# A change to a kernel

A Trainium2 kernel in Tile for eight cores. Each change is traced through the code before it is run; then its result is given, and at the end why.

## The inputs

From the reference program:

~~~python
kernel_name = 'mk_metaformer_d2_conv_nchw128_f904db'
~~~

The reference program's inputs, by name, type and shape, before any split over the cores:

~~~text
x: bfloat16 [32, 128, 32, 32]
L0_conv_gamma: bfloat16 [128]
L0_conv_beta: bfloat16 [128]
L0_conv_w_in: bfloat16 [256, 128]
L0_conv_b_in: bfloat16 [256]
L0_conv_w_ih: bfloat16 [512, 256]
L0_conv_b_ih: bfloat16 [512]
L0_conv_w_hh: bfloat16 [512, 512]
L0_conv_b_hh: bfloat16 [512]
L0_conv_w_out: bfloat16 [128, 512]
L0_conv_b_out: bfloat16 [128]
L0_ffn_router_w: bfloat16 [128, 8]
L0_ffn_router_b: bfloat16 [8]
L0_ffn_expert_w: bfloat16 [8, 128, 128]
L0_ffn_expert_b: bfloat16 [8, 128]
L1_conv_kernel: bfloat16 [128, 9, 1, 128]
L1_conv_bias: bfloat16 [128]
L1_ffn_W: bfloat16 [128, 128]
L1_ffn_V: bfloat16 [128, 128]
L1_ffn_gamma: bfloat16 [128]
L1_ffn_beta: bfloat16 [128]
~~~

## The kernel

This version passes the check below.

~~~python
from contextlib import ExitStack
import concourse.bass as bass
from concourse import mybir
from concourse.libnrt import PhysicalAddress, get_dma_mask_from_physical, logical_to_physical_core_id
from concourse.masks import make_identity
F32, F16, BF = mybir.dt.float32, mybir.dt.float16, mybir.dt.bfloat16
I32 = mybir.dt.int32
AF = mybir.ActivationFunctionType
ALU = mybir.AluOpType
AX = mybir.AxisListType
PSUM = bass.MemoryType.PSUM
GROUPS = [list(range(8))]
WARM = 28
WARM1 = 6
WARM_PE = 36
LATE = range(4, 8)
L, NC_ = 64, 64
TOL = 2.0 ** -7
SM = dict(gamma=0, beta=1, b_in=2, b_ih=4, b_hh=8, b_out=12, cb=13, g1=14, b1=15)
def input_shard_spec():
    return {"x": (("core_a", "core_b", "hbm"), None, None, None)}
def kernel(tc, ins, outs):
    nc = tc.nc
    mm, act, dve, pool = nc.tensor.matmul, nc.scalar.activation, nc.vector, nc.gpsimd
    out = outs[0]
    with tc.tile_pool(name="keep", bufs=1) as kp, tc.tile_pool(name="wk", bufs=2) as wk, \
            tc.tile_pool(name="pr", bufs=2, space=PSUM) as pr, tc.tile_pool(name="pw", bufs=4, space=PSUM) as pw:
        rnn_scope = ExitStack()
        rn = rnn_scope.enter_context(tc.tile_pool(name="rnn", bufs=1))
        dr = rnn_scope.enter_context(tc.tile_pool(name="dr", bufs=3, space=bass.MemoryType.DRAM))
        pre_scope = ExitStack()
        pre = pre_scope.enter_context(tc.tile_pool(name="pre", bufs=1))
        wide = [False, 0]
        def ps(long=False):
            if wide[0]:
                if long:
                    return pr.tile([128, 512], F32, name="accA")
                wide[1] += 1
                if wide[1] % 3 == 0:
                    return pr.tile([128, 512], F32, name="accB")
            return pw.tile([128, 512], F32, name="w")
        x_sb = kp.tile([128, 4096], BF, name="x_sb")
        for i in range(4):
            (nc.sync, nc.scalar)[i % 2].dma_start(out=x_sb[:, i * 1024:(i + 1) * 1024], in_=ins["x"][i].rearrange("c h w -> c (h w)"))
        idf = kp.tile([128, 128], F32, name="idf")
        make_identity(nc, idf[:])
        win_r = pre.tile([128, 2, 128], BF, name="win_r")
        nc.sync.dma_start(out=win_r[:], in_=ins["L0_conv_w_in"].rearrange("(m p) k -> p m k", p=128))
        wih_r = pre.tile([128, 4, 256], BF, name="wih_r")
        nc.scalar.dma_start(out=wih_r[:], in_=ins["L0_conv_w_ih"].rearrange("(m p) k -> p m k", p=128))
        wbig = pre.tile([128, 4, 512], BF, name="wbig")
        nc.sync.dma_start(out=wbig[:], in_=ins["L0_conv_w_hh"].rearrange("(m p) k -> p m k", p=128))
        smb = kp.tile([128, 16], BF, name="smb")
        for n_, (key, name, n) in enumerate((
                ("gamma", "L0_conv_gamma", 1), ("beta", "L0_conv_beta", 1), ("b_in", "L0_conv_b_in", 2),
                ("b_ih", "L0_conv_b_ih", 4), ("b_hh", "L0_conv_b_hh", 4), ("b_out", "L0_conv_b_out", 1),
                ("cb", "L1_conv_bias", 1), ("g1", "L1_ffn_gamma", 1), ("b1", "L1_ffn_beta", 1))):
            nc.sync.dma_start(out=smb[:, SM[key]:SM[key] + n], in_=ins[name].rearrange("(j p) -> p j", p=128))
        wout_r = kp.tile([128, 512], BF, name="wout_r")
        nc.sync.dma_start(out=wout_r[:], in_=ins["L0_conv_w_out"][:, :])
        rw = kp.tile([128, 8], BF, name="rw")
        nc.sync.dma_start(out=rw[:], in_=ins["L0_ffn_router_w"][:, :])
        rb1 = kp.tile([1, 8], BF, name="rb1")
        nc.sync.dma_start(out=rb1[:], in_=ins["L0_ffn_router_b"].rearrange("(o e) -> o e", o=1))
        ew = kp.tile([128, 8, 128], BF, name="ew")
        nc.sync.dma_start(out=ew[:], in_=ins["L0_ffn_expert_w"].rearrange("e d c -> d e c"))
        eb = kp.tile([128, 128], BF, name="eb")
        pool.memset(eb[:], 0.0)
        nc.sync.dma_start(out=eb[8:16, :], in_=ins["L0_ffn_expert_b"][:, :])
        ck = kp.tile([128, 9, 128], BF, name="ck")
        nc.sync.dma_start(out=ck[:], in_=ins["L1_conv_kernel"].rearrange("c k o d -> c (k o) d"))
        w1r = kp.tile([128, 128], BF, name="w1r")
        nc.sync.dma_start(out=w1r[:], in_=ins["L1_ffn_W"][:, :])
        v1r = kp.tile([128, 128], BF, name="v1r")
        nc.sync.dma_start(out=v1r[:], in_=ins["L1_ffn_V"][:, :])
        tch = kp.tile([128, 1], F32, name="tch")
        dve.memset(tch[:], 1.0)
        act(tch[:], tch[:], AF.Sqrt)
        one = kp.tile([128, 128], BF, name="one")
        dve.memset(one[:], 1.0)
        onef = kp.tile([128, 1], F32, name="onef")
        dve.memset(onef[:], 1.0)
        avg = kp.tile([128, 1], BF, name="avg")
        dve.memset(avg[:], 1.0 / 128)
        eps6 = kp.tile([128, 1], F32, name="eps6")
        dve.memset(eps6[:], 1e-6)
        nh = kp.tile([128, 32], F32, name="nh")
        dve.memset(nh[:], -0.5)
        idb = kp.tile([128, 128], BF, name="idb")
        idh = kp.tile([128, 128], F16, name="idh")
        cen = kp.tile([128, 128], BF, name="cen")
        dve.tensor_scalar(out=cen[:], in0=idf[:], scalar1=1.0 / 128, scalar2=None, op0=ALU.subtract)
        cenf = kp.tile([128, 128], F32, name="cenf")
        dve.tensor_scalar(out=cenf[:], in0=idf[:], scalar1=1.0 / 128, scalar2=None, op0=ALU.subtract)
        dve.tensor_copy(idb[:], idf[:])
        dve.tensor_copy(idh[:], idf[:])
        rbp = kp.tile([128, 4, 8], F32, name="rbp")
        for e in range(8):
            pool.memset(rbp[:, :, e:e + 1], -1e-6 * e)
        xg = rn.tile([128, 64, 4, 66], F16, name="xg")
        pool.memset(xg[:, :, :, 0:2], 0.0)
        gt = [kp.tile([128, 512], F16, name=f"gt{i}") for i in range(4)]
        for i in range(4):
            pool.memset(gt[i][:], 0.0)
        def center(xs, n, stat_rhs=None):
            pc = ps()
            mm(pc[:, 0:n], lhsT=cen[:], rhs=xs, start=True, stop=True)
            xc = wk.tile([128, 512], F16, name="xc", bufs=4)
            act(xc[:, 0:n], pc[:, 0:n], AF.Copy)
            yield 1
            sq = wk.tile([128, 512], BF, name="sq")
            act(sq[:, 0:n], pc[:, 0:n], AF.Square)
            yield 1
            pl = ps()
            plv = pl[:, 0:64].rearrange("p (j e) -> p j e", j=4)
            for j in range(n // 128):
                if stat_rhs is not None:
                    mm(plv[:, j, 0:8], lhsT=xc[:, j * 128:(j + 1) * 128], rhs=stat_rhs, start=True, stop=True)
                mm(plv[:, j, 8:9], lhsT=sq[:, j * 128:(j + 1) * 128], rhs=avg[:], start=True, stop=True)
            return xc, plv
        def rstd(plv, n, eps, dt):
            v = wk.tile([128, 4], F32, name="v4", bufs=4)
            j = n // 128
            act(v[:, 0:j], plv[:, 0:j, 8], AF.Copy, bias=eps)
            r = wk.tile([128, 4], dt, name="r4" + ("h" if dt == F16 else "f"), bufs=4)
            pool.tensor_tensor(out=r[:, 0:j], in0=v[:, 0:j], in1=nh[:, 0:j], op=ALU.pow)
            return r
        def spread(r, n=512, pr_=None):
            if pr_ is None:
                pr_ = ps()
            for j in range(n // 128):
                mm(pr_[:, j * 128:(j + 1) * 128], lhsT=r[:, j:j + 1].broadcast_to([128, 128]), rhs=idh[:], start=True, stop=True)
            return pr_
        ln0 = rn.tile([128, 64, 64], F16, name="ln0")
        sq0 = pre.tile([128, 8, 512], BF, name="sq0")
        r0 = kp.tile([128, 32], F16, name="r0")
        s0 = kp.tile([128, 32], F32, name="s0")
        bsum = kp.tile([128, 2, 8], F32, name="bsum")
        whh = kp.tile([128, 4, 512], BF, name="whh")
        wih = kp.tile([128, 2, 512], BF, name="wih")
        wou = kp.tile([128, 4, 128], BF, name="wou")
        win = kp.tile([128, 256], F32, name="win")
        wv1 = kp.tile([128, 2, 128], BF, name="wv1")
        w1T, v1T = wv1[:, 0, :], wv1[:, 1, :]
        pl0 = [pr.tile([128, 16], F32, name="accA"), pr.tile([128, 16], F32, name="accB")]
        dm = pr.tile([128, 128], F32, name="accB")
        def warm(k):
            for _ in range(k):
                mm(dm[:], lhsT=one[:], rhs=one[:], start=True, stop=True)
        def win_transpose():
            p = ps()
            for m in range(2):
                mm(p[:, m * 128:(m + 1) * 128], lhsT=win_r[:, m, :], rhs=idb[:], start=True, stop=True)
            dve.tensor_copy(win[:], p[:, 0:256])
        def transpose(w, k):
            p = ps()
            for m in range(4):
                mm(p[:, m * 128:(m + 1) * 128], lhsT=w[:, m, k * 128:(k + 1) * 128], rhs=idb[:], start=True, stop=True)
            return p
        def sqrts(h):
            sl = slice(16 * h, 16 * h + 16)
            act(s0[:, sl], pl0[h][:], AF.Sqrt, bias=eps6[:])
            with nc.allow_low_precision("fp16 is enough for a scale"):
                dve.reciprocal(out=r0[:, sl], in_=s0[:, sl])
        def variance(j):
            pc = ps()
            mm(pc[:], lhsT=cen[:], rhs=x_sb[:, j * 512:(j + 1) * 512], start=True, stop=True)
            act(sq0[:, j], pc[:], AF.Square)
        def varsum(j):
            for i in range(4):
                c = 4 * (j % 4) + i
                mm(pl0[j // 4][:, c:c + 1], lhsT=sq0[:, j, i * 128:(i + 1) * 128], rhs=avg[:], start=True, stop=True)
        def scale(j):
            pr_ = spread(r0[:, 4 * j:4 * j + 4])
            dve.scalar_tensor_tensor(out=ln0[:, :, 8 * j:8 * (j + 1)].rearrange("c p k -> c k p"),
                                     in0=pr_[:].rearrange("c (k p) -> c k p", p=64), scalar=1.0,
                                     in1=x_sb[:, j * 512:(j + 1) * 512].rearrange("c (k p) -> c k p", p=64),
                                     op0=ALU.mult, op1=ALU.mult, accum_out=bsum[:, 0, j:j + 1])
        def square(j):
            pc = ps()
            mm(pc[:], lhsT=cen[:], rhs=ln0[:, :, 8 * j:8 * j + 8], start=True, stop=True)
            jq = wk.tile([128, 512], BF, name="jk")
            act(jq[:], pc[:], AF.Square, accum_out=bsum[:, 1, j:j + 1])
        ENG = {mybir.EngineType.PE, mybir.EngineType.Activation, mybir.EngineType.DVE}
        order = ExitStack()
        order.enter_context(tc.manual_schedule(engines=ENG))
        warm(24)
        variance(0)
        variance(1)
        for j in range(2, 8):
            varsum(j - 2)
            variance(j)
            if j == 5:
                win_transpose()
                sqrts(0)
            warm(4)
        scale(0)
        scale(1)
        varsum(6)
        varsum(7)
        sqrts(1)
        for j in range(2, 8):
            scale(j)
            square(j - 2)
        square(6)
        square(7)
        psm = ps()
        mm(psm[:, 0:8], lhsT=cenf[:], rhs=bsum[:, 0, :], start=True, stop=True)
        part0 = kp.tile([128, 2], F32, name="part0")
        dve.tensor_reduce(out=part0[:, 0:1], in_=psm[:, 0:8], axis=AX.X, op=ALU.add)
        dve.tensor_reduce(out=part0[:, 1:2], in_=bsum[:, 1, :], axis=AX.X, op=ALU.add)
        sm = kp.tile([128, 16], F32, name="sm")
        dve.tensor_copy(sm[:], smb[:])
        bg = kp.tile([128, 4], F32, name="bg")
        dve.tensor_tensor(out=bg[:], in0=sm[:, 4:8], in1=sm[:, 8:12], op=ALU.add)
        for k in range(2):
            act(wih[:, k, :], transpose(wih_r, k)[:], AF.Copy)
        for k in range(2):
            act(whh[:, k, :], transpose(wbig, k)[:], AF.Copy)
        pw2 = transpose(wbig, 2)
        warm(24)
        act(tch[:], tch[:], AF.Tanh)
        def allreduce(part, tag, k=2):
            every = kp.tile([128, 8, k], F32, name="every" + tag)
            tot = kp.tile([128, k], F32, name="tot" + tag)
            with tc.collective(replica_groups=GROUPS, shared_outs=[every[:]], sems=1) as cc:
                (recv,) = cc.sems
                inc = cc.remote_dma_broadcast_einops(every[:], part[:], remote_sem=recv, repeat="R p f -> S p R f")
                cc.wait_inc(recv, inc, acquire=[every[:]])
            dve.tensor_reduce(out=tot[:], in_=every[:].rearrange("p r f -> p f r"), axis=AX.X, op=ALU.add)
            return tot
        def bn_affine(s1, s2, g, b, tag, now=None):
            mv = kp.tile([128, 6], F32, name="mv" + tag)
            n = 1.0 / 32768
            dve.scalar_tensor_tensor(out=mv[:, 2:3], in0=s1, scalar=n * n, in1=s1, op0=ALU.mult, op1=ALU.mult)
            dve.scalar_tensor_tensor(out=mv[:, 2:3], in0=s2, scalar=n, in1=mv[:, 2:3], op0=ALU.mult, op1=ALU.subtract)
            dve.tensor_scalar(out=mv[:, 2:3], in0=mv[:, 2:3], scalar1=0.0, scalar2=1e-5, op0=ALU.max, op1=ALU.add)
            pool.tensor_tensor(out=mv[:, 1:2], in0=mv[:, 2:3], in1=nh[:, 0:1], op=ALU.pow)
            if now:
                now(mv[:, 1:2])
            dve.tensor_scalar(out=mv[:, 4:5], in0=s1, scalar1=-n, scalar2=None, op0=ALU.mult)
            dve.tensor_tensor(out=mv[:, 3:4], in0=mv[:, 1:2], in1=g, op=ALU.mult)
            dve.scalar_tensor_tensor(out=mv[:, 5:6], in0=mv[:, 4:5], scalar=mv[:, 3:4], in1=b, op0=ALU.mult, op1=ALU.add)
            return mv[:, 3:4], mv[:, 5:6]
        wg = kp.tile([128, 256], F32, name="wg")
        dve.tensor_scalar(out=wg[:], in0=win[:], scalar1=sm[:, 0:1], scalar2=None, op0=ALU.mult)
        tot0 = allreduce(part0, "0")
        wa = kp.tile([128, 256], F16, name="wa")
        wz = kp.tile([128, 256], F16, name="wz")
        def weights0(r):
            dve.tensor_copy(whh[:, 2, :], pw2[:])
            dve.tensor_scalar(out=wa[:], in0=wg[:], scalar1=r, scalar2=None, op0=ALU.mult)
            pz0 = ps()
            mm(pz0[:, 0:256], lhsT=cen[:], rhs=wa[:], start=True, stop=True)
            act(wz[:, 0:128], pz0[:, 0:128], AF.Copy)
            act(wz[:, 128:256], pz0[:, 128:256], AF.Copy)
        a0, c0 = bn_affine(tot0[:, 0:1], tot0[:, 1:2], sm[:, 0:1], sm[:, 1:2], "0", weights0)
        pb = ps()
        for m in range(2):
            mm(pb[:, m:m + 1], lhsT=win[:, m * 128:(m + 1) * 128], rhs=c0, start=True, stop=True)
        bz = kp.tile([128, 2], F32, name="bz")
        dve.tensor_tensor(out=bz[:], in0=pb[:, 0:2], in1=sm[:, 2:4], op=ALU.add)
        dve.tensor_copy(whh[:, 3, :], transpose(wbig, 3)[:])
        def misc():
            p = ps()
            for k in range(4):
                mm(p[:, k * 128:(k + 1) * 128], lhsT=wout_r[:, k * 128:(k + 1) * 128], rhs=idb[:], start=True, stop=True)
            dve.tensor_copy(wou[:].rearrange("p a b -> p (a b)"), p[:])
            yield 1
            p = ps()
            mm(p[:, 256:384], lhsT=w1r[:], rhs=idb[:], start=True, stop=True)
            mm(p[:, 384:512], lhsT=v1r[:], rhs=idb[:], start=True, stop=True)
            dve.tensor_copy(wv1[:].rearrange("p a b -> p (a b)"), p[:, 256:512])
            yield 1
            prb = ps()
            mm(prb[:, 0:8], lhsT=one[0:1, :], rhs=rb1[:], start=True, stop=True)
            dve.tensor_tensor(out=rbp[:], in0=rbp[:], in1=prb[:, None, 0:8].broadcast_to([128, 4, 8]), op=ALU.add)
            yield 1
            pvv = ps()
            mm(pvv[:, 0:128], lhsT=v1r[:], rhs=v1r[:], start=True, stop=True)
            vab = wk.tile([128, 128], F32, name="vab")
            vrs = kp.tile([128, 1], F32, name="vrs")
            act(vab[:], pvv[:, 0:128], AF.Abs, accum_out=vrs[:])
            dve.tensor_scalar(out=bad[:, 0:1], in0=vrs[:], scalar1=1.21, scalar2=None, op0=ALU.is_gt)
        flg = kp.tile([1, 1], I32, name="flg")
        bad = kp.tile([128, 2], F32, name="bad")
        order.close()
        pre_scope.close()
        rn2 = rnn_scope.enter_context(tc.tile_pool(name="rnn2", bufs=1, reuse_waits="tile"))
        HA = rn2.tile([128, L, 2, NC_], F16, name="HA")
        HB = rn2.tile([128, L, 2, NC_], F16, name="HB")
        t2 = kp.tile([128, L, NC_], F16, name="t2")
        ln = kp.tile([128, L, NC_], F16, name="ln")
        order = ExitStack()
        order.enter_context(tc.manual_schedule(engines=ENG))
        hwA = [kp.tile([128, 2, NC_], F16, name=f"hwA{i}") for i in range(2)]
        hwB = [kp.tile([128, 2, NC_], F16, name=f"hwB{i}") for i in range(2)]
        def gates(p0, np_):
            n = 64 * np_
            inp = wk.tile([128, 2, 512], F16, name="inp")
            for m in range(2):
                pz = ps()
                mm(pz[:, 0:n], lhsT=wz[:, m * 128:(m + 1) * 128], rhs=ln0[:, p0:p0 + np_, :], start=True, stop=True)
                th = wk.tile([128, 512], F32, name="th")
                act(th[:, 0:n], pz[:, 0:n], AF.Tanh, bias=bz[:, m:m + 1])
                dve.scalar_tensor_tensor(out=inp[:, m, 0:n], in0=pz[:, 0:n], scalar=bz[:, m:m + 1], in1=th[:, 0:n],
                                         op0=ALU.add, op1=ALU.subtract)
                yield m + 1
            for m in range(4):
                pg = ps()
                for k in range(2):
                    mm(pg[:, 0:n], lhsT=wih[:, k, m * 128:(m + 1) * 128], rhs=inp[:, k, 0:n], start=k == 0, stop=k == 1)
                dst = xg[:, p0:p0 + np_, m, 2:66]
                src = pg[:, 0:n].rearrange("c (p k) -> c p k", p=np_)
                if m % 2 == 0:
                    act(dst, src, AF.Identity, bias=bg[:, m:m + 1])
                else:
                    dve.tensor_scalar(out=dst, in0=src, scalar1=bg[:, m:m + 1], scalar2=None, op0=ALU.add)
                if m % 2:
                    yield 1
        def step(p, shift, hin, hout):
            o = 1 if shift else 2
            g = xg[:, p, :, o:o + NC_]
            if hin is None:
                act(hout[0], g[:, 0:2, :], AF.Tanh)
                act(hout[1], g[:, 2:4, :], AF.Tanh)
                return
            acc = [pr.tile([128, 2, NC_], F32, name="accA"), pr.tile([128, 2, NC_], F32, name="accB")]
            for s in range(2):
                mm(acc[s][:], lhsT=idh[:], rhs=g[:, 2 * s:2 * s + 2, :], start=True, stop=False, skip_group_check=True)
            def w(k, m, last=False):
                mm(acc[m // 2][:, m % 2, :], lhsT=whh[:, k, m * 128:(m + 1) * 128], rhs=hin[k // 2][:, k % 2, :],
                   start=False, stop=last, skip_group_check=True)
            for k in range(2):
                for m in range(4):
                    w(k, m)
            for s in range(2):
                for k in (2, 3):
                    for m in (2 * s, 2 * s + 1):
                        w(k, m, k == 3)
                act(hout[s], acc[s][:], AF.Tanh)
        def post(p0, np_, by_dma, ig):
            P = slice(p0, p0 + np_)
            n, nj = 64 * np_, np_ // 2
            po = ps()
            for k in range(4):
                h = (HA if k < 2 else HB)[:, P, k % 2, :]
                mm(po[:, 0:n], lhsT=wou[:, k, :], rhs=h, start=k == 0, stop=k == 3)
                if k == 1:
                    yield 1
            t = wk.tile([128, 512], F16, name="t", bufs=4)
            dve.scalar_tensor_tensor(out=t[:, 0:n].rearrange("c (p k) -> c p k", p=np_), in0=po[:, 0:n].rearrange("c (p k) -> c p k", p=np_),
                                     scalar=sm[:, 12:13], in1=x_sb[:].rearrange("c (k p) -> c p k", p=L)[:, P, :],
                                     op0=ALU.add, op1=ALU.add)
            yield 2
            xc, plv = yield from center(t[:, 0:n], n, rw[:])
            rs = rstd(plv, n, 1e-5, F32)
            yield 2
            J = slice(0, nj)
            lg = wk.tile([128, 4, 8], F32, name="lg")
            dve.tensor_tensor(out=lg[:, J], in0=plv[:, J, 0:8], in1=rs[:, J, None].broadcast_to([128, nj, 8]), op=ALU.mult)
            dve.tensor_tensor(out=lg[:, J], in0=lg[:, J], in1=rbp[:, J], op=ALU.add)
            m8 = wk.tile([128, 4, 8], F32, name="m8")
            for j in range(nj):
                dve.max(m8[:, j, :], lg[:, j, :])
            s2 = wk.tile([128, 4, 1], F32, name="s2")
            dve.tensor_tensor(out=s2[:, J], in0=m8[:, J, 0:1], in1=m8[:, J, 1:2], op=ALU.add)
            u = wk.tile([128, 4, 8], F32, name="u")
            dve.scalar_tensor_tensor(out=u[:, J], in0=lg[:, J], scalar=2.0, in1=s2[:, J].broadcast_to([128, nj, 8]), op0=ALU.mult, op1=ALU.subtract)
            mk = wk.tile([128, 4, 8], F32, name="mk")
            dve.tensor_tensor(out=mk[:, J], in0=lg[:, J], in1=m8[:, J, 1:2].broadcast_to([128, nj, 8]), op=ALU.is_ge)
            mr = wk.tile([128, 4, 8], F32, name="mr")
            dve.tensor_tensor(out=mr[:, J], in0=mk[:, J], in1=rs[:, J, None].broadcast_to([128, nj, 8]), op=ALU.mult)
            yield 2
            act(u[:, J], u[:, J], AF.Sigmoid)
            gg = wk.tile([128, 4, 16], F16, name="gg", bufs=3)
            dve.tensor_tensor(out=gg[:, J, 0:8], in0=mr[:, J], in1=u[:, J], op=ALU.mult)
            dve.tensor_tensor(out=gg[:, J, 8:16], in0=mk[:, J], in1=u[:, J], op=ALU.mult)
            yield 2
            g16 = gt[ig]
            pt = ps()
            for j in range(nj):
                mm(pt[0:16, j * 128:(j + 1) * 128], lhsT=gg[:, j, :], rhs=idh[:], start=True, stop=True)
            act(g16[0:16, 0:n], pt[0:16, 0:n], AF.Copy)
            ga = wk.tile([128, 8, 512], F16, name="ga")
            for k, e in enumerate(by_dma):
                (nc.sync, nc.gpsimd)[k % 4 == 3].dma_start(out=ga[:, e, 0:n], in_=g16[e:e + 1, None, 0:n].broadcast_to([1, 128, n]))
            if len(by_dma) == 8:
                yield 4
            pes = [wk.tile([128, 512], F16, name=f"pe{e}") for e in range(8)]
            def experts(py, es, first=False):
                if first:
                    mm(py[:, 0:n], lhsT=eb[:], rhs=g16[:, 0:n], start=True, stop=False)
                for e in es:
                    mm(py[:, 0:n], lhsT=ew[:, e, :], rhs=pes[e][:, 0:n], start=False, stop=e == 7)
            py = None
            for e in range(0, 8, 2):
                pgs = []
                for e_ in (e, e + 1):
                    if e_ in by_dma:
                        g_ = ga[:, e_, 0:n]
                    else:
                        pg = ps()
                        for j in range(nj):
                            mm(pg[:, j * 128:(j + 1) * 128], lhsT=gg[:, j, e_:e_ + 1].broadcast_to([128, 128]), rhs=idh[:],
                               start=True, stop=True)
                        g_ = pg[:, 0:n]
                        if e_ % 2:
                            act(ga[:, e_, 0:n], g_, AF.Copy)
                            g_ = ga[:, e_, 0:n]
                    pgs.append(g_)
                for e_, g_ in zip((e, e + 1), pgs):
                    dve.tensor_tensor(out=pes[e_][:, 0:n], in0=g_, in1=xc[:, 0:n], op=ALU.mult)
                yield 1
                if e == 2:
                    py = ps(True)
                if e >= 2:
                    experts(py, (e - 2, e - 1), e == 2)
            experts(py, (6, 7))
            t2b = t2[:, P, :].rearrange("c p k -> c (p k)")
            dve.tensor_tensor(out=t2b, in0=py[:, 0:n], in1=t[:, 0:n], op=ALU.add)
            yield 2
            xc2, plv2 = yield from center(t2b, n)
            r2 = rstd(plv2, n, 1e-6, F16)
            yield 2
            pr2 = spread(r2, n)
            dve.tensor_tensor(out=ln[:, P, :].rearrange("c p k -> c (p k)"), in0=pr2[:, 0:n], in1=xc2[:, 0:n], op=ALU.mult)
        BLOCKS = {8: (0, 0), 16: (8, 1), 24: (16, 2), 32: (24, 3), 40: (32, 0), 48: (40, 1), 56: (48, 2), 60: (56, 3), 64: (60, 0)}
        slots = {}
        def run(gen, slot, at_most=None):
            slots.setdefault(slot, []).append(gen)
        def flush(slot):
            for gen in slots.pop(slot, ()):
                wait = next(gen, -1)
                if wait != -1:
                    run(gen, slot + (wait or 1))
        def zero_first(h):
            dve.memset(h.rearrange("p a (i k) -> p a i k", k=16)[:, :, :, 0:1], 0.0)
        g = gates(36, 2)
        next(g), next(g)
        warm(16)
        for _ in g:
            pass
        def first():
            for p0, np_, wait in ((38, 2, 0), (40, 4, 1), (44, 4, 2)):
                g = gates(p0, np_)
                next(g), next(g)
                yield wait
                next(g)
                if wait:
                    yield 1
                next(g)
                if p0 != 40:
                    yield 1
        f = first()
        next(f)
        run(f, 0)
        for p0, np_, at in ((48, 8, 6), (56, 8, 10), (0, 8, 14), (8, 8, 18), (16, 8, 23), (24, 8, 28), (32, 4, 34)):
            run(gates(p0, np_), at)
        run(misc(), 15)
        hin = None
        for i in range(WARM):
            hout = (hwA[i % 2][:], hwB[i % 2][:])
            step(L - WARM + i, True, hin, hout)
            hin = hout
            flush(i)
        h0 = (kp.tile([128, 2, NC_], F16, name="h0A"), kp.tile([128, 2, NC_], F16, name="h0B"))
        for s in range(2):
            dve.tensor_copy(h0[s][:], hin[s])
            zero_first(h0[s][:])
        guess = hin
        hin = (h0[0][:], h0[1][:])
        for p_ in range(L):
            hout = (HA[:, p_, :, :], HB[:, p_, :, :])
            step(p_, False, hin, hout)
            hin = hout
            if p_ + 1 in BLOCKS:
                b = BLOCKS[p_ + 1]
                run(post(b[0], p_ + 1 - b[0], range(8) if b[0] < 56 else LATE, b[1]), WARM + p_)
            if p_ < L - 1:
                flush(WARM + p_)
        order.close()
        wide[0] = True
        for i in range(WARM + L - 1, max(slots) + 60):
            flush(i)
        assert not slots
        wide[0] = False
        cbr = kp.tile([128, 128], BF, name="cbr")
        pool.memset(cbr[:], 0.0)
        nc.sync.dma_start(out=cbr[0:1, :], in_=ins["L1_conv_bias"].rearrange("(o c) -> o c", o=1))
        cin = [[kp.tile([128, 2, 40], BF, name=f"cin{g}{i}") for i in range(2)] for g in range(2)]
        for g in range(2):
            for i in range(2):
                pool.memset(cin[g][i][:], 0.0)
        x2 = kp.tile([128, 4, 1024], F16, name="x2")
        wxp = kp.tile([128, 4, 8 + 1024], F16, name="wxp")
        pool.memset(wxp[:, :, 0:8], 0.0)
        TAILS = {3: (0, 4), 7: (4, 4), 11: (8, 4), 15: (12, 4), 19: (16, 4), 23: (20, 4), **{r: (r - 1, 2) for r in (25, 27, 29, 31)}}
        w1s = kp.tile([128, len(TAILS)], F32, name="w1s")
        w2s = kp.tile([128, len(TAILS)], F32, name="w2s")
        def row(a, g, r):
            i = slice(2 * g, 2 * g + 2) if g is not None else slice(0, 4)
            return a[:, 32 * (r % 2):32 * (r % 2) + 32, :].rearrange("c p (i k) -> c i k p", k=16)[:, i, r // 2, :]
        ended = [0]
        xls = []
        def tail(r, nr, ib):
            n, last = 128 * nr, r >= 28
            pc = ps()
            mm(pc[:, 0:n], lhsT=cen[:], rhs=x2[:, :, r * 32:(r + nr) * 32], start=True, stop=True)
            xc = wk.tile([128, 512], F16, name="xc", bufs=4)
            sq = wk.tile([128, 512], BF, name="sq")
            if last:
                act(sq[:, 0:n], pc[:, 0:n], AF.Square)
                dve.tensor_copy(xc[:, 0:n], pc[:, 0:n])
            else:
                act(xc[:, 0:n], pc[:, 0:n], AF.Copy)
                yield 1
                act(sq[:, 0:n], pc[:, 0:n], AF.Square)
            yield 2
            pl = ps()[:, 0:64] if nr == 4 else pc[:, 256:320]
            plv = pl.rearrange("p (j e) -> p j e", j=4)
            for j in range(nr):
                mm(plv[:, j, 8:9], lhsT=sq[:, j * 128:(j + 1) * 128], rhs=avg[:], start=True, stop=True)
            rs = rstd(plv, n, 1e-5, F16)
            yield 3
            pr_ = spread(rs, n, None if nr == 4 else pc)
            yield 1
            xl = wk.tile([128, 512], F16, name="xl", bufs=5)
            xls.append(xl)
            for h in range(0, n, 256):
                dve.tensor_tensor(out=xl[:, h:h + 256], in0=pr_[:, h:h + 256], in1=xc[:, h:h + 256], op=ALU.mult)
                yield 1
            yield 1
            ended[0] += ended[0] > 0
            pq = pr.tile([128, 512], F32, name=("accA", "accB")[ended[0] % 2]) if ended[0] else ps()
            mm(pq[:, 0:n], lhsT=w1T, rhs=xl[:, 0:n], start=True, stop=True)
            wx, pqv = wxp[:, :, 8 + r * 32:8 + (r + nr) * 32], pq[:, 0:n].rearrange("c (i t) -> c i t", i=4)
            if r >= 20:
                dve.tensor_scalar(out=wx, in0=pqv, scalar1=1.0, scalar2=0.0, op0=ALU.mult, op1=ALU.add, accum_out=w1s[:, ib:ib + 1])
            else:
                act(wx, pqv, AF.Copy, accum_out=w1s[:, ib:ib + 1])
            yield 1
            jk = wk.tile([128, 512], BF, name="jk")
            act(jk[:, 0:n], pq[:, 0:n], AF.Square, accum_out=w2s[:, ib:ib + 1])
        def conv():
            with tc.manual_schedule(engines=ENG):
                for g in range(2):
                    dve.tensor_copy(cin[g][0][:, :, 4:36], row(ln, g, 0))
                for r in range(32):
                    pcv = [pr.tile([128, 2, 32], F32, name="accA" if g == 0 else "accB") for g in range(2)]
                    y = wk.tile([128, 4, 32], F16, name="y", bufs=6)
                    for g in range(2):
                        mm(pcv[g][:], lhsT=cbr[:], rhs=one[:, 0:64], start=True, stop=False)
                        for k in range(9):
                            mm(pcv[g][:], lhsT=ck[:, k, :], rhs=cin[g][r % 2][:, :, k:k + 32], start=False, stop=k == 8)
                        if r < 31:
                            dve.scalar_tensor_tensor(out=cin[g][(r + 1) % 2][:, :, 4:36], in0=pcv[g][:], scalar=0.0,
                                                     in1=row(ln, g, r + 1), op0=ALU.max, op1=ALU.add)
                        act(y[:, 2 * g:2 * g + 2, :], pcv[g][:], AF.Relu)
                    pool.tensor_tensor(out=x2[:, :, r * 32:(r + 1) * 32], in0=row(t2, None, r), in1=y[:], op=ALU.add)
                    if r in TAILS:
                        run(tail(*TAILS[r], list(TAILS).index(r)), r + (r < 30) + (r < 28))
                    if r < 31:
                        flush(r)
            ended[0] = 1
            for r in range(31, max(slots) + 20):
                flush(r)
            assert not slots
        slots = {}
        conv()
        df = kp.tile([128, 2, 2, NC_ - 1], F16, name="df")
        vm = kp.tile([128, 1], F32, name="vm")
        for s in range(2):
            dve.tensor_tensor(out=df[:, s], in0=guess[s][:, :, 1:NC_], in1=hin[s][:, :, 0:NC_ - 1], op=ALU.subtract)
        dve.tensor_reduce(out=vm[:], in_=df[:].rearrange("p a b c -> p (a b c)"), axis=AX.X, op=ALU.max, apply_absolute_value=True)
        dve.tensor_scalar(out=bad[:, 1:2], in0=vm[:], scalar1=TOL, scalar2=None, op0=ALU.is_le)
        dve.tensor_scalar(out=bad[:, 1:2], in0=bad[:, 1:2], scalar1=0.5, scalar2=None, op0=ALU.is_lt)
        ys = [kp.tile([128, 128], F16, name=f"ys{i}") for i in range(4)]
        for i in range(4):
            pool.memset(ys[i][:], 0.0)
        yw = [[kp.tile([128, 128], F16, name=f"yw{i}{j}") for j in range(2)] for i in range(4)]
        def vin(i, p, shift):
            o = (0 if shift else 8) + p
            pa = pr.tile([128, 128], F32, name="accA" if i == 0 else "accB") if i < 2 else ps()[:, 0:128]
            mm(pa[:], lhsT=idh[:], rhs=wxp[:, i, o:o + 1017:8], start=True, stop=False)
            return pa
        def vstep(pa, yin, yout):
            mm(pa[:], lhsT=v1T, rhs=yin, start=False, stop=True)
            act(yout, pa[:], AF.Sigmoid)
        def chain(i, ym, outb):
            cur = ys[i][:]
            steps = [(p, True) for p in range(8 - WARM1, 8)] + [(p, False) for p in range(8)]
            pa = vin(i, *steps[0])
            yield
            for n_, (p, shift) in enumerate(steps):
                y = yw[i][p % 2][:] if shift else ym[i][:, p, :]
                vstep(pa, cur, y)
                cur = y
                if p == 7 and shift:
                    dve.memset(cur[:, 0:1], 0.0)
                yield
                if n_ + 1 < len(steps):
                    pa = vin(i, *steps[n_ + 1])
                if not shift:
                    dve.tensor_tensor(out=outb[i][:, p::8], in0=x2[:, i, p::8], in1=cur, op=ALU.add)
                yield
        def norm1(tag):
            part1 = kp.tile([128, 3], F32, name="part1" + tag)
            dve.tensor_reduce(out=part1[:, 0:1], in_=w1s[:], axis=AX.X, op=ALU.add)
            dve.tensor_reduce(out=part1[:, 1:2], in_=w2s[:], axis=AX.X, op=ALU.add)
            dve.tensor_tensor(out=part1[:, 2:3], in0=bad[:, 0:1], in1=bad[:, 1:2], op=ALU.add)
            tot1 = allreduce(part1, "1" + tag, 3)
            a1, c1 = bn_affine(tot1[:, 0:1], tot1[:, 1:2], sm[:, 14:15], sm[:, 15:16], "1" + tag)
            for i in range(4):
                dve.tensor_scalar(out=wxp[:, i, 8:], in0=wxp[:, i, 8:], scalar1=a1, scalar2=c1, op0=ALU.mult, op1=ALU.add)
            return tot1
        dst = out.rearrange("(r i) c h w -> i c r (h w)", i=4)
        rnn_scope.close()
        with tc.tile_pool(name="l1", bufs=1) as l1:
            tot1 = norm1("")
            ym = [l1.tile([128, 8, 128], F16, name=f"ym{i}") for i in range(4)]
            outb = [l1.tile([128, 1024], BF, name=f"outb{i}") for i in range(4)]
            with tc.manual_schedule(engines={mybir.EngineType.PE, mybir.EngineType.Activation}):
                chains = [chain(i, ym, outb) for i in range(4)]
                pd = ps()
                for _ in range(WARM_PE):
                    mm(pd[:, 0:128], lhsT=w1T, rhs=xls[-1][:, 0:128], start=True, stop=True)
                next(chains[0]), next(chains[1])
                n_ = 0
                while chains:
                    at = chains[:2] + (chains[2 + n_ % 2:3 + n_ % 2] if n_ else [])
                    if n_ in (1, 2):
                        next(at[-1])
                    n_ += 1
                    for half in range(2):
                        for c_ in at:
                            if next(c_, -1) == -1 and c_ in chains:
                                chains.remove(c_)
                pf = ps()
                mm(pf[0:1, 0:1], lhsT=tot1[:, 2:3], rhs=onef[:], start=True, stop=True)
            dve.tensor_scalar(out=flg[:], in0=pf[0:1, 0:1], scalar1=0.5, scalar2=None, op0=ALU.is_gt)
            order = ExitStack()
            order.enter_context(tc.manual_schedule(engines={mybir.EngineType.SP, mybir.EngineType.Pool}))
            ev = [l1.tile([128, 7, 1024], BF, name=f"ev{i}") for i in range(4)]
            hear = l1.tile([128, 8, 2], F32, name="hear")
            pieces = [(i, p, p + n_) for i, n_ in ((0, 32), (1, 64), (2, 64), (3, 64)) for p in range(0, 128, n_)]
            pieces[2:4] = [(0, 64, 128)]
            nsem = len(pieces)
            with tc.collective(replica_groups=GROUPS, shared_outs=[e_[:] for e_ in ev] + [hear[:]], sems=nsem + 1) as cc:
                inc = cc.remote_dma_broadcast_einops(hear[:], bad[:], remote_sem=cc.sems[nsem], repeat="R p f -> S p R f")
                for arm in tc.SwitchCoreId([mybir.EngineType.Pool, mybir.EngineType.SP], n=128):
                    me, chip = arm.logical % 8, arm.logical - arm.logical % 8
                    cores = [PhysicalAddress.from_phys(logical_to_physical_core_id(chip + r, 0)) for r in range(8)]
                    masks = [get_dma_mask_from_physical(c_.phys, cores[0].phys) if r else 0 for r, c_ in enumerate(cores)]
                    if me:
                        for k, (i, p, q_) in enumerate(pieces):
                            cc.remote_dma(ev[i][p:q_, me - 1, :], outb[i][p:q_, :], remote_sem=cc.sems[k], pid=cores[0].pnc,
                                          routing_id=cores[0].rid, dma_engine_mask=masks[me])
                    else:
                        cc.wait_entry_barrier(synchronizes=[])
                        for k, (i, p, q_) in enumerate(pieces):
                            for o in {0: (0, 1), 5: (2, 3)}.get(k, ()):
                                (nc.sync, nc.gpsimd)[o % 2].dma_start(out=dst[o][:, 0, :], in_=outb[o][:])
                            cc.wait_inc(cc.sems[k], sum(m_.bit_count() for m_ in masks), acquire=[ev[i][p:q_]])
                            nc.sync.dma_start(out=dst[i][p:q_, 1:8, :], in_=ev[i][p:q_])
                cc.wait_inc(cc.sems[nsem], inc, acquire=[hear[:]])
        redo = nc.values_load(flg[:], min_val=0, max_val=1)
        order.close()
        with tc.If(redo > 0, preferred_fallthrough_block=False):
            with tc.tile_pool(name="fb", bufs=1) as fb:
                xg = fb.tile([128, 64, 4, 66], F16, name="xg2")
                pool.memset(xg[:, :, :, 0:2], 0.0)
                ln0 = fb.tile([128, 64, 64], F16, name="ln02")
                HA = fb.tile([128, L, 2, NC_], F16, name="HA2")
                HB = fb.tile([128, L, 2, NC_], F16, name="HB2")
                for j in range(8):
                    scale(j)
                for q_ in range(8):
                    for _ in gates(8 * q_, 8):
                        pass
                for s_ in range(2):
                    dve.memset((HA, HB)[s_][:, L - 1, :, :], 0.0)
                with tc.For_i(0, 16, 1):
                    for s_ in range(2):
                        dve.tensor_copy(h0[s_][:, :, 1:NC_], (HA, HB)[s_][:, L - 1, :, 0:NC_ - 1])
                        zero_first(h0[s_][:])
                    cur = (h0[0][:], h0[1][:])
                    for p_ in range(L):
                        ho = (HA[:, p_, :, :], HB[:, p_, :, :])
                        step(p_, False, cur, ho)
                        cur = ho
                for b in range(8):
                    for _ in post(8 * b, 8, (), b % 4):
                        pass
                conv()
            norm1("f")
            with tc.tile_pool(name="l1f", bufs=1) as l1:
                ym = [l1.tile([128, 8, 128], F16, name="ymf")] * 4
                outb = [l1.tile([128, 1024], BF, name=f"outbf{i}") for i in range(4)]
                ev = [l1.tile([128, 8, 1024], BF, name=f"evf{i}") for i in range(4)]
                for i in range(4):
                    with tc.For_i(0, 127, 1):
                        cur = ys[i][:]
                        for p_ in range(8):
                            vstep(vin(i, p_, False), cur, ym[i][:, p_, :])
                            cur = ym[i][:, p_, :]
                        dve.tensor_copy(ys[i][:, 1:128], ym[i][:, 7, 0:127])
                    dve.tensor_copy(yw[i][0][:, 1:128], ym[i][:, 7 - WARM1, 0:127])
                    dve.memset(yw[i][0][:, 0:1], 0.0)
                    dve.tensor_copy(ys[i][:], yw[i][0][:])
                    for _ in chain(i, ym, outb):
                        pass
                with tc.collective(replica_groups=GROUPS, shared_outs=[e_[:] for e_ in ev], sems=4) as cc:
                    incs = [cc.remote_dma_broadcast_einops(ev[i][:], outb[i][:], remote_sem=cc.sems[i], repeat="R p f -> S p R f")
                            for i in range(4)]
                    for i in range(4):
                        cc.wait_inc(cc.sems[i], incs[i], acquire=[ev[i][:]])
                for i in range(4):
                    nc.sync.dma_start(out=dst[i], in_=ev[i][:])
~~~

## The check

Each version is built for the chip and then run in the instruction-level simulator with its race detector on. The run must end, and the outputs must be finite and agree with the reference within bounds. A version can fail by a data race, a semaphore race, a deadlock, NaN or inf, wrong values, a read of memory that it has not written, or a refusal by the build. The simulator fills memory that was never written with NaN and refuses most reads of bytes that still belong to an earlier tile. Tile gives a tile its slot at its first write; tiles of one tag take their slots in the order in which the code first writes them, while other ready work may be reordered; a deadlock over slots is found when the kernel is built.

## Change 1, to the kernel above

~~~diff
--- before.py
+++ after.py
@@ -503,9 +503,12 @@
             return a[:, 32 * (r % 2):32 * (r % 2) + 32, :].rearrange("c p (i k) -> c i k p", k=16)[:, i, r // 2, :]
         ended = [0]
         xls = []
+        def free():
+            ended[0] += ended[0] > 0
+            return pr.tile([128, 512], F32, name=("accA", "accB")[ended[0] % 2]) if ended[0] else ps()
         def tail(r, nr, ib):
             n, last = 128 * nr, r >= 28
-            pc = ps()
+            pc = free()
             mm(pc[:, 0:n], lhsT=cen[:], rhs=x2[:, :, r * 32:(r + nr) * 32], start=True, stop=True)
             xc = wk.tile([128, 512], F16, name="xc", bufs=4)
             sq = wk.tile([128, 512], BF, name="sq")
@@ -531,8 +534,7 @@
                 dve.tensor_tensor(out=xl[:, h:h + 256], in0=pr_[:, h:h + 256], in1=xc[:, h:h + 256], op=ALU.mult)
                 yield 1
             yield 1
-            ended[0] += ended[0] > 0
-            pq = pr.tile([128, 512], F32, name=("accA", "accB")[ended[0] % 2]) if ended[0] else ps()
+            pq = free()
             mm(pq[:, 0:n], lhsT=w1T, rhs=xl[:, 0:n], start=True, stop=True)
             wx, pqv = wxp[:, :, 8 + r * 32:8 + (r + nr) * 32], pq[:, 0:n].rearrange("c (i t) -> c i t", i=4)
             if r >= 20:
~~~

### Trace

1. The diff hunk by hunk.
 - Hunk 1 adds `free()`, which moves `ended[0]` on and takes an "accA" or "accB" tile from `pr` when `ended[0]` is nonzero, else `ps()`. In `tail`, `pc` now comes from `free()` instead of `ps()`.
 - Hunk 2 replaces the two `pq` lines with `pq = free()`, the same expression. Touched: PSUM tags accA and accB (two banks each), tag "w" of `pw` (four banks), and the parity counter.

2. Shapes and space. `pc` is [128, 512] F32, 2 KiB, one bank. The accA and accB tags already hold [128, 512] tiles, so PSUM stays at 2 tags x 2 + 4 = 8 banks. Operands of `mm`, `act` and `dve` keep their memory kinds.

3. How long does each `pc` live? With nr == 4 it is dead after the Square at s+1, s being its start slot. With nr == 2, `pl` is `pc[:, 256:320]` and `spread(rs, n, None if nr == 4 else pc)` writes it again, so it lives until the `xl` multiply. From the yields, a non-last tail has stats at s+3, spread at s+6, first xl at s+7. nr 2 gives pq at s+9, nr 4 gives pq at s+10.

4. Start slots from `r + (r < 30) + (r < 28)`: rows 0, 4, 8, 12, 16, 20 start at 5, 9, 13, 17, 21, 25; row 24 at 27; row 26 at 29; row 28 at 30; row 30 at 31. Rows 28 and 30 are `last`, with xl at s+6.

5. First `conv()` call. `ended[0]` is 0 through the manual loop, so every `pc` there is `ps()`, as before. After `ended[0] = 1`, slot 31 gives pq16 = 2 (accA), then pc30 = 3 (accB). Next: pq20 at 35 = 4 (accA), pq24 at 36 = 5 (accB), two pqs at 38 = 6 and 7, pq30 at 39 = 8 (accA). Does the accB tile at 7 wait on something later? It needs a slot back from pc30 or pq24, both last read at slot 37 (for pc30 the xl, 31 + 6), which is written earlier. That closes; the first call completes with one "w" tile fewer and `ended[0] = 8`.

6. Is `ended` reset before the second `conv()`, inside `tc.If(redo > 0...)`? No line does so. The fallback is emitted at build whatever `flg` turns out to be. So in the second trace `free()` takes accA or accB inside the row loop, where `pcv` needs one accA and one accB per row.

7. Counting on from 8 in the second call: pc0 at 5 = 9 (accB), pc4 at 9 = 10 (accA), pc8 at 13 = 11 (accB), pq0 at 15 = 12 (accA), pc12 at 17 = 13 (accB), pq4 at 19 = 14 (accA), pc16 at 21 = 15 (accB), pq8 at 23 = 16 (accA), pc20 at 25 = 17 (accB). In slot 27, tail 24 was queued at r = 25 and tail 12 only by flush(26), so pc24 = 18 (accA) and pq12 = 19 (accB). pc26 at 29 = 20 (accA), pc28 at 30 = 21 (accB).

8. Do the early ones block? pc0 holds one accB slot during slots 5 to 6 only; row 6's pcv uses the other. Short holders are released by instructions already written, so rows up to 29 proceed.

9. Rows 28 to 30. pc24 takes an accA slot in flush(27) and needs it until its spread at slot 33 and xl at 34. Rows 28 and 29 reuse the second accA slot in turn. In flush(29) pc26 takes that second slot and holds it until its xl at 36. At r = 30, `mm(pcv[0]...)` needs an accA slot, and both belong to pc24 and pc26.

10. Can either be released first? The loop flushes only to slot 30 (`if r < 31: flush(r)`); slots 33 to 36 are emitted after the manual block. That block fixes code order on PE, Activation and DVE, so tail 24's stats and tail 26's Square, both written in `flush(30)`, come after row 30's matmuls, and those spreads and multiplies depend on them. The row 30 matmul waits for the release, and the release waits for instructions behind it: a cycle. In the old code these `pc` tiles were "w" tiles, and the only accA/accB tiles of a tail were pqs, read to their end one slot later.

11. Weighing. The main path survives, and a deadlock over slots is found when the kernel is built, so no value or race fault precedes this. The slot cycle in the fallback's conv depends on no data, since the branch is traced at build. Forecast: the build reports a deadlock over accA slots at row 30 of the second conv.

Verdict before the run: it deadlocks (chance of passing: 4 in 100).

### Result

The version deadlocked.

~~~text
concourse.bass_interp.DeadlockException: Deadlock detected!
Tile accA_10639 (needed by I-10642, InstMatmult from kernel.py::555) is waiting for a slot of tag 'accA' (without tag= or offset=, a tile's tag is its name) of pool 'pr' (bufs=2); all of that tag's slots are held by accA_10555, accA_10633.
If the tiles on a line above must be live at the same time, raise bufs= for their tag or give some of them another tag.
Core 0, ins I-10643, InstMatmult from kernel.py::557 deadlocked waiting for instruction I-10642, InstMatmult from kernel.py::555 to start in instruction I-10643
Core 0, ins I-10644, InstMatmult from kernel.py::557 deadlocked waiting for instruction I-10643, InstMatmult from kernel.py::557 to start in instruction I-10644
Core 0, ins I-10645, InstMatmult from kernel.py::557 deadlocked waiting for instruction I-10644, InstMatmult from kernel.py::557 to start in instruction I-10645
Core 0, ins I-10652, InstTensorScalarPtr from kernel.py::559 deadlocked waiting for instruction I-106
~~~

## Trying a fix

Steps 6 and 10 found this. accA_10639, needed by I-10642, is row 30's pcv[0] in the second conv(); counting instruction numbers back gives accA_10633 as pc26 and accA_10555 as pc24. The second conv() must start with ended[0] at 0, as the first does.

~~~diff
--- before.py
+++ after.py
@@ -546,4 +546,5 @@
             act(jk[:, 0:n], pq[:, 0:n], AF.Square, accum_out=w2s[:, ib:ib + 1])
         def conv():
+            ended[0] = 0
             with tc.manual_schedule(engines=ENG):
                 for g in range(2):
~~~

With the reset, every tail tile taken during the rows of either conv() comes from ps(), so only pcv uses accA and accB there. The second call repeats the first call's slot order, which scheduling had already passed. After the rows, pc30 still takes accB and frees it at slot 37, before the accB pq at slot 38. PSUM stays at 8 banks. The remaining risk is a later fault in the fallback that the deadlock hid. Chance of passing: 93 in 100.

The patched version passed the check.

The run confirms that both `conv()` calls build with `ended[0] = 0` and that the deadlock hid no second fault of the build. The pass does not show that the body of `tc.If(redo > 0` was executed, so it says less about the values and races of the fallback; the patched version was not run on a chip. The patch cures the fault and keeps `free()`. It gives up `accA`/`accB` for `pq` during the second call's rows. The reset is needed only alongside `pc = free()`: the kernel above enters that call with 7 and passes.

## Why change 1 failed

A slot of a tag comes back only after the last use of the tile that holds it. A manual schedule keeps code order on each engine it lists, among the instructions written inside it. When all slots of the tag are held, the build deadlocks if each holder has a use that stands behind the instruction that needs a slot, on the same engine or through work that waits for that instruction. The rule comes from the check's slot order, the code and the message. Before the change `pc = ps()` used tag "w"; of a tail's tiles only `pq` took these tags, read to its end one slot later.

On a chip. The build stops while the instructions are being ordered, so no program exists and nothing reaches a chip.

The trace in hindsight. Steps 6, 7, 9 and 10 decided it: the uncleared counter, the tag parity and row 30 with two held `accA` slots.

Step 8 is false in "Short holders are released by instructions already written": the first `pc`'s Square is written in `flush(6)`, after row 6's matmuls. Row 6 goes on only because the tag has a second slot.

The failing run settles that the build reaches a row matmul with both `accA` slots held. The patched version settles that the use of these tags after the row loop builds in both calls.

To carry over. When a helper starts choosing a tile's tag by a mutable counter, check what value the counter holds at every later call of the function that runs the helper, including a fallback emitted only as a branch. Under a manual schedule, then check that each tile of a tag shared with the loop has its last use written before the loop needs that slot again.
